# A change to a kernel

A Trainium2 kernel in Tile for eight cores. Each change is traced through the code before it is run; then its result is given, and at the end why.

## The reference

~~~python
import numpy as np
import jax
import jax.numpy as jnp
def _softmax(x, axis=-1):
    return jax.nn.softmax(x, axis=axis)
def _gelu(x):
    return jax.nn.gelu(x, approximate=True)
def _silu(x):
    return jax.nn.silu(x)
def _sigmoid(x):
    return jax.nn.sigmoid(x)
def _layernorm(x, axis=-1, eps=1e-05):
    m = jnp.mean(x, axis=axis, keepdims=True)
    v = jnp.var(x, axis=axis, keepdims=True)
    return (x - m) / jnp.sqrt(v + eps)
def _scatter_add(tgt, idx, src, axis=0):
    return tgt.at[idx].add(src)
def _segment_sum(src, seg, n):
    return jax.ops.segment_sum(src, seg, n)
kernel_name = 'mk_seq_postln_d1_jaxref_r8_995574'
def setup_float32(seed: int=0):
    np.random.seed(seed)
    _w = jnp.asarray
    def _L0_attn_setup():
        import jax, jax.numpy as jnp
        import numpy as np
        B, S, DM = (2, 256, 256)
        H, KVH, HD = (16, 4, 128)
        REP = H // KVH
        ROPE_BASE = 10000.0
        EPS = 1e-06
        def _rope_tables(seq_len, dim):
            inv_freq = 1.0 / ROPE_BASE ** (jnp.arange(0, dim, 2, dtype=jnp.float32) / dim)
            t = jnp.arange(seq_len, dtype=jnp.float32)
            freqs = jnp.outer(t, inv_freq)
            emb = jnp.concatenate([freqs, freqs], -1)
            return (jnp.cos(emb), jnp.sin(emb))
        def _rotate_half(x):
            d = x.shape[-1] // 2
            return jnp.concatenate([-x[..., d:], x[..., :d]], axis=-1)
        key = jax.random.key(0)
        k0, k1, k2, k3, k4 = jax.random.split(key, 5)
        w = lambda k, o, i: jax.random.normal(k, (o, i), jnp.float32) * (1.0 / np.sqrt(i))
        return {'x': jax.random.normal(k0, (B, S, DM), jnp.float32), 'Wq': w(k1, H * HD, DM), 'Wk': w(k2, KVH * HD, DM), 'Wv': w(k3, KVH * HD, DM), 'Wo': w(k4, DM, H * HD)}
    _L0_attn_in = _L0_attn_setup()
    def _L0_ffn_setup():
        import jax, jax.numpy as jnp
        import numpy as np
        D_MODEL = 256
        HIDDEN = int(2 * D_MODEL * 4 / 3)
        def ternary_quant(w):
            s = jnp.mean(jnp.abs(w))
            q = jnp.clip(jnp.round(w / s), -1.0, 1.0) * s
            return w + jax.lax.stop_gradient(q - w)
        key = jax.random.key(0)
        k0, k1, k2, k3 = jax.random.split(key, 4)
        x = jax.random.normal(k0, (4, 512, D_MODEL), dtype=jnp.float32)
        std_in = 1.0 / np.sqrt(D_MODEL)
        std_h = 1.0 / np.sqrt(HIDDEN)
        w1 = jax.random.uniform(k1, (HIDDEN, D_MODEL), jnp.float32, -std_in, std_in)
        w3 = jax.random.uniform(k2, (HIDDEN, D_MODEL), jnp.float32, -std_in, std_in)
        w2 = jax.random.uniform(k3, (D_MODEL, HIDDEN), jnp.float32, -std_h, std_h)
        return {'x': x, 'w1': w1, 'w3': w3, 'w2': w2}
    _L0_ffn_in = _L0_ffn_setup()
    _d = {'L0_attn_x': _L0_attn_in['x'], 'L0_attn_Wq': _L0_attn_in['Wq'], 'L0_attn_Wk': _L0_attn_in['Wk'], 'L0_attn_Wv': _L0_attn_in['Wv'], 'L0_attn_Wo': _L0_attn_in['Wo'], 'L0_ffn_w1': _L0_ffn_in['w1'], 'L0_ffn_w3': _L0_ffn_in['w3'], 'L0_ffn_w2': _L0_ffn_in['w2']}
    _x0 = _d['L0_attn_x']
    _d['L0_attn_x'] = jax.random.normal(jax.random.fold_in(jax.random.key(0), 1), (1, 1024, 256), dtype=_x0.dtype)
    del _x0
    return _d
def reference_float32(L0_attn_x, L0_attn_Wq, L0_attn_Wk, L0_attn_Wv, L0_attn_Wo, L0_ffn_w1, L0_ffn_w3, L0_ffn_w2):
    def _L0_attn_ref(x, Wq, Wk, Wv, Wo):
        import jax, jax.numpy as jnp
        import numpy as np
        B, S, DM = (2, 256, 256)
        H, KVH, HD = (16, 4, 128)
        REP = H // KVH
        ROPE_BASE = 10000.0
        EPS = 1e-06
        def _rope_tables(seq_len, dim):
            inv_freq = 1.0 / ROPE_BASE ** (jnp.arange(0, dim, 2, dtype=jnp.float32) / dim)
            t = jnp.arange(seq_len, dtype=jnp.float32)
            freqs = jnp.outer(t, inv_freq)
            emb = jnp.concatenate([freqs, freqs], -1)
            return (jnp.cos(emb), jnp.sin(emb))
        def _rotate_half(x):
            d = x.shape[-1] // 2
            return jnp.concatenate([-x[..., d:], x[..., :d]], axis=-1)
        bsz, seq_len, _ = x.shape
        q = (x @ Wq.T).reshape(bsz, seq_len, H, HD).transpose(0, 2, 1, 3)
        k = (x @ Wk.T).reshape(bsz, seq_len, KVH, HD).transpose(0, 2, 1, 3)
        v = (x @ Wv.T).reshape(bsz, seq_len, KVH, HD).transpose(0, 2, 1, 3)
        cos, sin = _rope_tables(seq_len, HD)
        cos, sin = (cos[None, None], sin[None, None])
        q = q * cos + _rotate_half(q) * sin
        k = k * cos + _rotate_half(k) * sin
        k = jnp.repeat(k, REP, axis=1)
        v = jnp.repeat(v, REP, axis=1)
        qf = jax.nn.elu(q) + 1.0
        kf = jax.nn.elu(k) + 1.0
        qf_t = qf.transpose(2, 0, 1, 3)
        kf_t = kf.transpose(2, 0, 1, 3)
        v_t = v.transpose(2, 0, 1, 3)
        def step(carry, inp):
            state, z = carry
            q_s, k_s, v_s = inp
            state = state + k_s[..., :, None] * v_s[..., None, :]
            z = z + k_s
            num = jnp.einsum('bhe,bhed->bhd', q_s, state)
            den = jnp.einsum('bhe,bhe->bh', q_s, z)[..., None] + EPS
            return ((state, z), num / den)
        init = (jnp.zeros((bsz, H, HD, HD), x.dtype), jnp.zeros((bsz, H, HD), x.dtype))
        _, out = jax.lax.scan(step, init, (qf_t, kf_t, v_t))
        out = out.transpose(1, 0, 2, 3).reshape(bsz, seq_len, H * HD)
        return out @ Wo.T
    def _L0_ffn_ref(x, w1, w3, w2):
        import jax, jax.numpy as jnp
        import numpy as np
        D_MODEL = 256
        HIDDEN = int(2 * D_MODEL * 4 / 3)
        def ternary_quant(w):
            s = jnp.mean(jnp.abs(w))
            q = jnp.clip(jnp.round(w / s), -1.0, 1.0) * s
            return w + jax.lax.stop_gradient(q - w)
        w1q = ternary_quant(w1)
        w3q = ternary_quant(w3)
        w2q = ternary_quant(w2)
        h1 = jnp.einsum('bsd,hd->bsh', x, w1q)
        h3 = jnp.einsum('bsd,hd->bsh', x, w3q)
        g = jax.nn.silu(h1) * h3
        return jnp.einsum('bsh,dh->bsd', g, w2q)
    x = L0_attn_x
    x = _layernorm(x + _L0_attn_ref(x, L0_attn_Wq, L0_attn_Wk, L0_attn_Wv, L0_attn_Wo), axis=-1)
    x = _layernorm(x + _L0_ffn_ref(x, L0_ffn_w1, L0_ffn_w3, L0_ffn_w2), axis=-1)
    return x
_drawn_inputs = setup_float32
def setup_float32(seed=0):
    import zlib
    import numpy as np
    out = dict(_drawn_inputs(seed))
    spreads = {}
    factors = {}
    for name, (base, spread) in spreads.items():
        noise = np.random.default_rng([zlib.crc32(name.encode()), seed]).standard_normal(out[name].shape)
        drawn = base * np.exp(spread * noise) if base else spread * noise
        out[name] = jnp.asarray(drawn.astype(out[name].dtype))
    for name, factor in factors.items():
        out[name] = (out[name] * factor).astype(out[name].dtype)
    return out
def setup_inputs():
    return {k: jnp.asarray(v).astype(jnp.bfloat16) for k, v in setup_float32(0).items()}
def reference(**inputs):
    out = reference_float32(**{k: v.astype(jnp.float32) for k, v in inputs.items()})
    return jax.tree.map(lambda v: v.astype(jnp.bfloat16), out)
~~~

## The kernel

This version passes the check below.

~~~python
import ml_dtypes
import numpy as np
from concourse import bass, mybir
BF = mybir.dt.bfloat16
F32 = mybir.dt.float32
AF = mybir.ActivationFunctionType
ALU = mybir.AluOpType
AX = mybir.AxisListType
G = [list(range(8))]
HEADS = ("core_a", "core_b")
def input_shard_spec():
    return {
        "L0_attn_x": (None, "hbm", None),
        "L0_attn_Wq": (HEADS, None),
        "L0_attn_Wk": (HEADS, None),
        "L0_attn_Wv": (HEADS, None),
        "L0_attn_Wo": (None, HEADS),
    }
def _tables():
    bf = ml_dtypes.bfloat16
    inv = 1.0 / 10000.0 ** (np.arange(0, 128, 2, dtype=np.float32) / 128.0)
    ang = np.arange(1024, dtype=np.float32)[None, :] * np.concatenate([inv, inv])[:, None].astype(np.float32)
    cs = np.stack([np.cos(ang), np.sin(ang)], 1)
    cs = cs.reshape(128, 2, 2, 512).transpose(2, 0, 1, 3)
    ident = np.eye(128, dtype=np.float32)
    rotT = np.zeros((128, 128), np.float32)
    for f in range(64):
        rotT[f + 64, f] = -1.0
        rotT[f, f + 64] = 1.0
    mask = np.triu(np.ones((128, 128), np.float32))
    consts = np.concatenate([ident, rotT, mask], 1)
    par = np.tile(np.array([0, 1] * 4, np.float32)[None, :], (128, 1))
    return np.ascontiguousarray(cs).astype(bf), consts.astype(bf), par
def kernel(tc, ins, outs):
    nc = tc.nc
    x, Wq, Wk, Wv, Wo = (ins["L0_attn_" + n] for n in ("x", "Wq", "Wk", "Wv", "Wo"))
    w1, w3, w2 = (ins["L0_ffn_" + n] for n in ("w1", "w3", "w2"))
    out = outs[0]
    cs_np, consts_np, par_np = _tables()
    cs_d = nc.inline_tensor(cs_np, "rope_cs")
    consts_d = nc.inline_tensor(consts_np, "mat_consts")
    par_d = nc.inline_tensor(par_np, "parity")
    pid_sp = nc.sync.partition_id()
    pid_v = nc.vector.partition_id()
    from contextlib import ExitStack
    with ExitStack() as st:
        pool = st.enter_context(tc.sbuf_pool(name="sbuf", bufs=1))
        wk = st.enter_context(tc.sbuf_pool(name="work", bufs=2))
        pp = st.enter_context(tc.psum_pool(name="ps", bufs=2))
        p1 = st.enter_context(tc.psum_pool(name="ps1", bufs=1))
        xT = pool.tile([128, 2, 512], BF, name="xT")
        wkT = pool.tile([128, 2, 128], BF, name="wkT")
        wvT = pool.tile([128, 2, 128], BF, name="wvT")
        wqT = pool.tile([128, 2, 512], BF, name="wqT")
        woT = pool.tile([128, 4, 256], BF, name="woT")
        w1T = pool.tile([128, 2, 768], BF, name="w1T")
        w3T = pool.tile([128, 2, 768], BF, name="w3T")
        w2T = pool.tile([128, 6, 256], BF, name="w2T")
        cs = pool.tile([128, 2, 512], BF, name="cs")
        con = pool.tile([128, 384], BF, name="con")
        par = pool.tile([128, 8], F32, name="par")
        xres = pool.tile([128, 256], BF, name="xres")
        nc.sync.dma_start_transpose(out=wkT[:], in_=Wk[:, :])
        nc.sync.dma_start_transpose(out=xT[:], in_=x[0])
        nc.sync.dma_start_transpose(out=wvT[:], in_=Wv[:, :])
        nc.sync.dma_start_transpose(out=wqT[:], in_=Wq[:, :])
        nc.scalar.dma_start(out=con[:], in_=consts_d[:, :])
        nc.sync.dma_start(out=cs[:], in_=cs_d[bass.ds(pid_sp % 2, 1)].rearrange("o p a t -> p (o a) t"))
        nc.scalar.dma_start(out=par[:], in_=par_d[:, :])
        nc.sync.dma_start_transpose(out=woT[:], in_=Wo[:, :])
        for wT, w in ((w1T, w1), (w3T, w3)):
            nc.sync.dma_start_transpose(out=wT[:, :, 0:640], in_=w[0:640, :])
            nc.sync.dma_start_transpose(out=wT[:, :, 640:768], in_=w[554:682, :])
        nc.sync.dma_start_transpose(out=w2T[:, 0:5, :], in_=w2[:, 0:640])
        nc.sync.dma_start_transpose(out=w2T[:, 5:6, :], in_=w2[:, 554:682])
        nc.sync.dma_start(out=xres[:], in_=x[0, bass.ds((pid_sp // 2) * 128, 128), :])
        ident, rotT, mask = con[:, 0:128], con[:, 128:256], con[:, 256:384]
        v = pool.tile([128, 4, 130], BF, name="v")
        nc.gpsimd.memset(v[:, :, 128:130], 1.0)
        ones = pool.tile([128, 128], F32, name="ones")
        nc.gpsimd.memset(ones[:], 1.0)
        mhalf = pool.tile([128, 1], F32, name="mhalf")
        nc.gpsimd.memset(mhalf[:], -0.5)
        ysend = pool.tile([128, 8, 256], BF, name="ysend")
        nc.gpsimd.memset(ysend[:], 0.0)
        kf = pool.tile([128, 512], BF, name="kf")
        qf = pool.tile([128, 4, 512], BF, name="qf")
        def feature_block(wT, col, dst):
            ps = pp.tile([128, 512], F32, name="ps_blk")
            for k in range(2):
                nc.tensor.matmul(ps[:], lhsT=wT[:, k, col:col + 128], rhs=xT[:, k, :], start=k == 0, stop=k == 1)
            raw = wk.tile([128, 512], BF, name="raw")
            nc.scalar.activation(out=raw[:], in_=ps[:], func=AF.Copy)
            uw = wk.tile([128, 2, 512], BF, name="uw")
            nc.vector.tensor_tensor(out=uw[:], in0=raw[:].unsqueeze(1).to_broadcast([128, 2, 512]), in1=cs[:], op=ALU.mult)
            yps = pp.tile([128, 512], F32, name="ps_y")
            nc.tensor.matmul(yps[:], lhsT=ident, rhs=uw[:, 0, :], start=True, stop=False)
            nc.tensor.matmul(yps[:], lhsT=rotT, rhs=uw[:, 1, :], start=False, stop=True)
            e = wk.tile([128, 512], BF, name="e")
            nc.scalar.activation(out=e[:], in_=yps[:], func=AF.Exp)
            nc.vector.tensor_scalar(out=e[:], in0=e[:], scalar1=1.0, scalar2=None, op0=ALU.min)
            nc.vector.scalar_tensor_tensor(out=dst, in0=yps[:], scalar=1.0, in1=e[:], op0=ALU.add, op1=ALU.max)
        feature_block(wkT, 0, kf[:])
        vps = p1.tile([128, 4, 128], F32, name="ps_m")
        for c in range(4):
            for k in range(2):
                nc.tensor.matmul(vps[:, c, :], lhsT=xT[:, k, c * 128:(c + 1) * 128], rhs=wvT[:, k, :], start=k == 0, stop=k == 1)
        nc.scalar.activation(out=v[:, :, 0:128], in_=vps[:], func=AF.Copy)
        ktp = p1.tile([128, 4, 128], BF, name="ps_m")
        for c in range(4):
            nc.tensor.transpose(ktp[:, c, :], kf[:, c * 128:(c + 1) * 128], ident)
        kt = pool.tile([128, 4, 128], BF, name="kt")
        nc.vector.tensor_copy(out=kt[:], in_=ktp[:])
        stp = p1.tile([128, 2, 512], F32, name="ps_av")
        regions = [stp[:, 0, 0:129], stp[:, 0, 129:258], stp[:, 1, 0:129], stp[:, 1, 129:258]]
        for i, n in enumerate((4, 1, 2, 3)):
            for c in range(n):
                nc.tensor.matmul(regions[i], lhsT=kt[:, c, :], rhs=v[:, c, 0:129], start=c == 0, stop=c == n - 1)
        smine = pool.tile([128, 130], BF, name="smine")
        nc.gpsimd.memset(smine[:], 0.0)
        nc.vector.tensor_copy(out=smine[:, 0:129], in_=regions[0])
        sall = pool.tile([128, 8, 130], BF, name="sall")
        with tc.collective(replica_groups=G, shared_outs=[sall[:]], sems=1) as cc:
            (recv,) = cc.sems
            inc = cc.remote_dma_broadcast_einops(sall[:], smine[:], remote_sem=recv, repeat="R p f -> S p R f")
            cc.wait_inc(recv, inc, acquire=[sall[:]])
        for h in range(4):
            feature_block(wqT, h * 128, qf[:, h, :])
        S = pool.tile([128, 4, 130], BF, name="S")
        nc.vector.tensor_scalar(
            out=S[:, 0, 0:129], in0=sall[:, bass.ds((pid_v // 2) * 2, 1), 0:129].rearrange("p o f -> p (o f)"),
            scalar1=par[:, bass.ds(pid_v, 1)], scalar2=None, op0=ALU.mult)
        for i in (1, 2, 3):
            nc.vector.tensor_tensor(out=S[:, i, 0:129], in0=regions[i], in1=S[:, 0, 0:129], op=ALU.add)
        for c in range(4):
            sl = slice(c * 128, (c + 1) * 128)
            sp = pp.tile([128, 4, 128], F32, name="ps_blk")
            nc.tensor.matmul(sp[:], lhsT=kf[:, sl], rhs=qf[:, :, sl], start=True, stop=True)
            A = wk.tile([128, 4, 128], BF, name="A")
            nc.vector.tensor_tensor(out=A[:], in0=sp[:], in1=mask.unsqueeze(1).to_broadcast([128, 4, 128]), op=ALU.mult)
            av = p1.tile([128, 2, 512], F32, name="ps_av")
            for h in range(4):
                o = av[:, h // 2, (h % 2) * 129:(h % 2) * 129 + 129]
                nc.tensor.matmul(o, lhsT=A[:, h, :], rhs=v[:, c, 0:129], start=True, stop=False)
                nc.tensor.matmul(o, lhsT=qf[:, h, sl], rhs=S[:, c, 0:129], start=False, stop=True)
            av4 = av[:, :, 0:258].rearrange("p b (h f) -> p b h f", f=129)
            den = wk.tile([128, 2, 2, 1], F32, name="den")
            nc.vector.tensor_scalar(out=den[:], in0=av4[:, :, :, 128:129], scalar1=1e-6, scalar2=None, op0=ALU.add)
            rec = wk.tile([128, 2, 2, 1], F32, name="rec")
            nc.vector.reciprocal(out=rec[:], in_=den[:])
            o_tok = wk.tile([128, 2, 2, 128], BF, name="o_tok")
            nc.vector.tensor_tensor(out=o_tok[:], in0=av4[:, :, :, 0:128], in1=rec[:].to_broadcast([128, 2, 2, 128]), op=ALU.mult)
            otp = p1.tile([128, 4, 128], BF, name="ps_m")
            for h in range(4):
                nc.tensor.transpose(otp[:, h, :], o_tok[:, h // 2, h % 2, :], ident)
            oT = wk.tile([128, 4, 128], BF, name="oT")
            nc.scalar.activation(out=oT[:], in_=otp[:], func=AF.Copy)
            yp = pp.tile([128, 256], F32, name="ps_y")
            for h in range(4):
                nc.tensor.matmul(yp[:], lhsT=oT[:, h, :], rhs=woT[:, h, :], start=h == 0, stop=h == 3)
            nc.vector.tensor_copy(out=ysend[:, bass.ds(pid_v % 2 + 2 * c, 1), :].rearrange("p o f -> p (o f)"), in_=yp[:])
        yall = pool.tile([128, 8, 256], BF, name="yall")
        with tc.collective(replica_groups=G, shared_outs=[yall[:]], sems=1) as cc:
            (recv,) = cc.sems
            inc = cc.remote_dma_broadcast_einops(yall[:], ysend[:], remote_sem=recv, rearrange="R p S f -> S p R f")
            cc.wait_inc(recv, inc, acquire=[yall[:]])
        nc.gpsimd.memset(w2T[0:86, 5, :], 0.0)
        part = pool.tile([128, 5], F32, name="part")
        junk = pool.tile([128, 2, 768], BF, name="junk")
        for i, wT in enumerate((w1T, w3T)):
            nc.scalar.activation(out=junk[:, :, 0:640], in_=wT[:, :, 0:640], func=AF.Abs, accum_out=part[:, 2 * i:2 * i + 1])
            nc.scalar.activation(out=junk[:, :, 726:768], in_=wT[:, :, 726:768], func=AF.Abs, accum_out=part[:, 2 * i + 1:2 * i + 2])
        nc.scalar.activation(out=junk[:].rearrange("p a b -> p (a b)"), in_=w2T[:].rearrange("p a b -> p (a b)"), func=AF.Abs, accum_out=part[:, 4:5])
        tot = p1.tile([128, 5], F32, name="ps_m")
        nc.tensor.matmul(tot[:], lhsT=ones[:], rhs=part[:], start=True, stop=True)
        tots = pool.tile([128, 5], F32, name="tots")
        nc.vector.tensor_copy(out=tots[:], in_=tot[:])
        s = pool.tile([128, 3], F32, name="s")
        nc.vector.tensor_tensor(out=s[:, 0:2], in0=tots[:, 0:4:2], in1=tots[:, 1:4:2], op=ALU.add)
        nc.vector.tensor_copy(out=s[:, 2:3], in_=tots[:, 4:5])
        nc.vector.tensor_scalar(out=s[:], in0=s[:], scalar1=1.0 / (682 * 256), scalar2=None, op0=ALU.mult)
        half = pool.tile([128, 3], F32, name="half")
        nhalf = pool.tile([128, 3], F32, name="nhalf")
        nc.vector.tensor_scalar(out=half[:], in0=s[:], scalar1=0.5, scalar2=None, op0=ALU.mult)
        nc.vector.tensor_scalar(out=nhalf[:], in0=s[:], scalar1=-0.5, scalar2=None, op0=ALU.mult)
        fin = pool.tile([128, 1], F32, name="fin")
        nc.vector.tensor_tensor(out=fin[:], in0=half[:, 0:1], in1=s[:, 1:2], op=ALU.mult)
        nc.vector.tensor_tensor(out=fin[:], in0=fin[:], in1=s[:, 2:3], op=ALU.mult)
        q1 = pool.tile([128, 2, 768], BF, name="q1")
        q3 = pool.tile([128, 2, 768], BF, name="q3")
        q2 = pool.tile([128, 6, 256], BF, name="q2")
        for i, (wT, q) in enumerate(((w1T, q1), (w3T, q3), (w2T, q2))):
            wf = wT[:].rearrange("p a b -> p (a b)")
            qq = q[:].rearrange("p a b -> p (a b)")
            neg = wk.tile([128, 1536], BF, name="neg")
            nc.vector.tensor_scalar(out=neg[:], in0=wf, scalar1=nhalf[:, i:i + 1], scalar2=None, op0=ALU.is_lt)
            nc.vector.scalar_tensor_tensor(out=qq, in0=wf, scalar=half[:, i:i + 1], in1=neg[:], op0=ALU.is_gt, op1=ALU.subtract)
        def layernorm(src, dst):
            st6 = wk.tile([128, 6], F32, name="st6")
            nc.vector.bn_stats(out=st6[:], in_=src)
            mv = wk.tile([128, 2], F32, name="mv")
            nc.vector.bn_aggr(out=mv[:], in_=st6[:])
            ve = wk.tile([128, 1], F32, name="ve")
            nc.gpsimd.tensor_scalar(out=ve[:], in0=mv[:, 1:2], scalar1=1e-5, scalar2=None, op0=ALU.add)
            nc.gpsimd.tensor_tensor(out=ve[:], in0=ve[:], in1=mhalf[:], op=ALU.pow)
            nc.vector.tensor_scalar(out=dst, in0=src, scalar1=mv[:, 0:1], scalar2=ve[:], op0=ALU.subtract, op1=ALU.mult)
        zp = pp.tile([128, 256], F32, name="ps_y")
        nc.tensor.matmul(zp[:], lhsT=ident, rhs=xres[:], start=True, stop=False)
        for r in range(8):
            nc.tensor.matmul(zp[:], lhsT=ident, rhs=yall[:, r, :], start=False, stop=r == 7)
        x1 = pool.tile([128, 256], F32, name="x1")
        layernorm(zp[:], x1[:])
        x1b = pool.tile([128, 256], BF, name="x1b")
        nc.vector.tensor_copy(out=x1b[:], in_=x1[:])
        xtp = p1.tile([128, 2, 128], BF, name="ps_m")
        for k in range(2):
            nc.tensor.transpose(xtp[:, k, :], x1b[:, k * 128:(k + 1) * 128], ident)
        x1T = pool.tile([128, 2, 128], BF, name="x1T")
        nc.vector.tensor_copy(out=x1T[:], in_=xtp[:])
        gT = pool.tile([128, 6, 128], BF, name="gT")
        for b in range(2):
            h1 = pp.tile([128, 3, 128], F32, name="ps_blk")
            h3 = pp.tile([128, 3, 128], F32, name="ps_y")
            for hp, q in ((h1, q1), (h3, q3)):
                for j in range(3):
                    jj = b * 3 + j
                    for k in range(2):
                        nc.tensor.matmul(hp[:, j, :], lhsT=q[:, k, jj * 128:(jj + 1) * 128], rhs=x1T[:, k, :], start=k == 0, stop=k == 1)
            th = wk.tile([128, 3, 128], F32, name="th")
            nc.scalar.activation(out=th[:], in_=h1[:], func=AF.Tanh, scale=half[:, 0:1])
            sl_ = wk.tile([128, 3, 128], F32, name="sl_")
            nc.vector.scalar_tensor_tensor(out=sl_[:], in0=th[:], scalar=1.0, in1=h1[:], op0=ALU.add, op1=ALU.mult)
            nc.vector.tensor_tensor(out=gT[:, b * 3:b * 3 + 3, :], in0=sl_[:], in1=h3[:], op=ALU.mult)
        fp = p1.tile([128, 256], F32, name="ps_m")
        for j in range(6):
            nc.tensor.matmul(fp[:], lhsT=gT[:, j, :], rhs=q2[:, j, :], start=j == 0, stop=j == 5)
        z2 = pool.tile([128, 256], F32, name="z2")
        nc.vector.scalar_tensor_tensor(out=z2[:], in0=fp[:], scalar=fin[:], in1=x1[:], op0=ALU.mult, op1=ALU.add)
        xo = pool.tile([128, 256], BF, name="xo")
        layernorm(z2[:], xo[:])
        every = pool.tile([128, 8, 256], BF, name="every")
        with tc.collective(replica_groups=G, shared_outs=[every[:]], sems=1) as cc:
            (recv,) = cc.sems
            inc = cc.remote_dma_broadcast_einops(every[:], xo[:], remote_sem=recv, repeat="R p f -> S p R f")
            cc.wait_inc(recv, inc, acquire=[every[:]])
        ov = out[0].rearrange("(g h p) f -> p h g f", g=2, p=128)
        for g in range(2):
            nc.sync.dma_start(out=ov[:, :, g, :], in_=every[:].rearrange("p (h g) f -> p h g f", g=2)[:, :, g, :])
~~~

## The check

Each version is built for the chip and then run in the instruction-level simulator with its race detector on. The run must end, and the outputs must be finite and agree with the reference within bounds. A version can fail by a data race, a semaphore race, a deadlock, NaN or inf, wrong values, a read of memory that it has not written, or a refusal by the build. The simulator fills memory that was never written with NaN and refuses most reads of bytes that still belong to an earlier tile. Tile gives a tile its slot at its first write; tiles of one tag take their slots in the order in which the code first writes them, while other ready work may be reordered; a deadlock over slots is found when the kernel is built.

## Change 1, to the kernel above

~~~diff
--- before.py
+++ after.py
@@ -1,3 +1,4 @@
+from contextlib import ExitStack
 import ml_dtypes
 import numpy as np
 from concourse import bass, mybir
@@ -8,6 +9,8 @@
 AX = mybir.AxisListType
 G = [list(range(8))]
 HEADS = ("core_a", "core_b")
+HID = 682
+WIN = 86
 def input_shard_spec():
     return {
         "L0_attn_x": (None, "hbm", None),
@@ -29,20 +32,21 @@
         rotT[f, f + 64] = 1.0
     mask = np.triu(np.ones((128, 128), np.float32))
     consts = np.concatenate([ident, rotT, mask], 1)
-    par = np.tile(np.array([0, 1] * 4, np.float32)[None, :], (128, 1))
-    return np.ascontiguousarray(cs).astype(bf), consts.astype(bf), par
+    tab = np.zeros((128, 16), np.float32)
+    tab[:, 0:8] = np.arange(8) % 2
+    tab[:, 8:16] = 1.0
+    tab[0:6, 15] = 0.0
+    tab[WIN:, 8:16] = 0.0
+    return np.ascontiguousarray(cs).astype(bf), consts.astype(bf), tab
 def kernel(tc, ins, outs):
     nc = tc.nc
     x, Wq, Wk, Wv, Wo = (ins["L0_attn_" + n] for n in ("x", "Wq", "Wk", "Wv", "Wo"))
     w1, w3, w2 = (ins["L0_ffn_" + n] for n in ("w1", "w3", "w2"))
     out = outs[0]
-    cs_np, consts_np, par_np = _tables()
+    cs_np, consts_np, tab_np = _tables()
     cs_d = nc.inline_tensor(cs_np, "rope_cs")
     consts_d = nc.inline_tensor(consts_np, "mat_consts")
-    par_d = nc.inline_tensor(par_np, "parity")
-    pid_sp = nc.sync.partition_id()
-    pid_v = nc.vector.partition_id()
-    from contextlib import ExitStack
+    tab_d = nc.inline_tensor(tab_np, "core_tab")
     with ExitStack() as st:
         pool = st.enter_context(tc.sbuf_pool(name="sbuf", bufs=1))
         wk = st.enter_context(tc.sbuf_pool(name="work", bufs=2))
@@ -53,30 +57,40 @@
         wvT = pool.tile([128, 2, 128], BF, name="wvT")
         wqT = pool.tile([128, 2, 512], BF, name="wqT")
         woT = pool.tile([128, 4, 256], BF, name="woT")
-        w1T = pool.tile([128, 2, 768], BF, name="w1T")
-        w3T = pool.tile([128, 2, 768], BF, name="w3T")
-        w2T = pool.tile([128, 6, 256], BF, name="w2T")
         cs = pool.tile([128, 2, 512], BF, name="cs")
         con = pool.tile([128, 384], BF, name="con")
-        par = pool.tile([128, 8], F32, name="par")
+        tab = pool.tile([128, 16], F32, name="tab")
         xres = pool.tile([128, 256], BF, name="xres")
-        nc.sync.dma_start_transpose(out=wkT[:], in_=Wk[:, :])
+        w13n = pool.tile([96, 2, 256], BF, name="w13n")
+        w2n = pool.tile([32, 8, 96], BF, name="w2n")
         nc.sync.dma_start_transpose(out=xT[:], in_=x[0])
-        nc.sync.dma_start_transpose(out=wvT[:], in_=Wv[:, :])
+        nc.scalar.dma_start_transpose(out=wkT[:], in_=Wk[:, :])
+        pid_g = nc.gpsimd.partition_id()
+        nc.gpsimd.dma_start(out=cs[:], in_=cs_d[bass.ds(pid_g % 2, 1)].rearrange("o p a t -> p (o a) t"))
+        nc.scalar.dma_start(out=con[:], in_=consts_d[:, :])
         nc.sync.dma_start_transpose(out=wqT[:], in_=Wq[:, :])
-        nc.scalar.dma_start(out=con[:], in_=consts_d[:, :])
-        nc.sync.dma_start(out=cs[:], in_=cs_d[bass.ds(pid_sp % 2, 1)].rearrange("o p a t -> p (o a) t"))
-        nc.scalar.dma_start(out=par[:], in_=par_d[:, :])
+        nc.scalar.dma_start_transpose(out=wvT[:], in_=Wv[:, :])
         nc.sync.dma_start_transpose(out=woT[:], in_=Wo[:, :])
-        for wT, w in ((w1T, w1), (w3T, w3)):
-            nc.sync.dma_start_transpose(out=wT[:, :, 0:640], in_=w[0:640, :])
-            nc.sync.dma_start_transpose(out=wT[:, :, 640:768], in_=w[554:682, :])
-        nc.sync.dma_start_transpose(out=w2T[:, 0:5, :], in_=w2[:, 0:640])
-        nc.sync.dma_start_transpose(out=w2T[:, 5:6, :], in_=w2[:, 554:682])
-        nc.sync.dma_start(out=xres[:], in_=x[0, bass.ds((pid_sp // 2) * 128, 128), :])
+        zt = pool.tile([128, 512], BF, name="zt")
+        nc.vector.memset(zt[:], 0.0)
+        nc.vector.memset(w13n[64:96, :, :], 0.0)
+        nc.vector.memset(w2n[:], 0.0)
+        v = pool.tile([128, 4, 130], BF, name="v")
+        nc.vector.memset(v[:, :, 128:130], 1.0)
+        emine = pool.tile([128, 136], BF, name="emine")
+        nc.vector.memset(emine[:], 0.0)
+        pid_v = nc.vector.partition_id()
+        pid_s = nc.sync.partition_id()
+        nc.sync.dma_start(out=tab[:], in_=tab_d[:, :])
+        last = HID - WIN
+        w_start = nc.s_assert_within(pid_s * WIN - (pid_s // 7) * (7 * WIN - last), 0, last, skip_runtime_bounds_check_because="86 pid - 6 [pid = 7] lies in 0..596")
+        nc.sync.dma_start(out=w13n[0:WIN, 0, :], in_=w1[bass.ds(w_start, WIN), :])
+        nc.sync.dma_start(out=w13n[0:WIN, 1, :], in_=w3[bass.ds(w_start, WIN), :])
+        w2r = w2[bass.ds(pid_s * 32, 32), :]
+        nc.sync.dma_start(out=w2n[:, 0:7, 0:WIN], in_=w2r[:, 0:7 * WIN].rearrange("p (r i) -> p r i", r=7))
+        nc.sync.dma_start(out=w2n[:, 7, 6:WIN], in_=w2r[:, 7 * WIN:HID])
+        nc.sync.dma_start(out=xres[:], in_=x[0, bass.ds((pid_s // 2) * 128, 128), :])
         ident, rotT, mask = con[:, 0:128], con[:, 128:256], con[:, 256:384]
-        v = pool.tile([128, 4, 130], BF, name="v")
-        nc.gpsimd.memset(v[:, :, 128:130], 1.0)
         ones = pool.tile([128, 128], F32, name="ones")
         nc.gpsimd.memset(ones[:], 1.0)
         mhalf = pool.tile([128, 1], F32, name="mhalf")
@@ -84,65 +98,124 @@
         ysend = pool.tile([128, 8, 256], BF, name="ysend")
         nc.gpsimd.memset(ysend[:], 0.0)
         kf = pool.tile([128, 512], BF, name="kf")
-        qf = pool.tile([128, 4, 512], BF, name="qf")
-        def feature_block(wT, col, dst):
-            ps = pp.tile([128, 512], F32, name="ps_blk")
-            for k in range(2):
-                nc.tensor.matmul(ps[:], lhsT=wT[:, k, col:col + 128], rhs=xT[:, k, :], start=k == 0, stop=k == 1)
+        qf = pool.tile([128, 4, 4, 128], BF, name="qf")
+        def warm(n, lhsT, rhs):
+            for _ in range(n):
+                d = pp.tile([128, 512], F32, name="ps_blk")
+                nc.tensor.matmul(d[:], lhsT=lhsT, rhs=rhs, start=True, stop=True)
+        warm(7, zt[:, 0:128], zt[:])
+        def rope_elu(ps, cs_ap, shp, dst, min_engine):
             raw = wk.tile([128, 512], BF, name="raw")
-            nc.scalar.activation(out=raw[:], in_=ps[:], func=AF.Copy)
+            nc.scalar.activation(out=raw[:], in_=ps, func=AF.Copy)
             uw = wk.tile([128, 2, 512], BF, name="uw")
-            nc.vector.tensor_tensor(out=uw[:], in0=raw[:].unsqueeze(1).to_broadcast([128, 2, 512]), in1=cs[:], op=ALU.mult)
+            if shp is None:
+                o, r = uw[:], raw[:].unsqueeze(1).to_broadcast([128, 2, 512])
+            else:
+                o = uw[:].rearrange("p a (h t) -> p a h t", h=4)
+                r = raw[:].rearrange("p (h t) -> p h t", h=4).unsqueeze(1).to_broadcast([128, 2, 4, 128])
+            nc.vector.tensor_tensor(out=o, in0=r, in1=cs_ap, op=ALU.mult)
             yps = pp.tile([128, 512], F32, name="ps_y")
             nc.tensor.matmul(yps[:], lhsT=ident, rhs=uw[:, 0, :], start=True, stop=False)
             nc.tensor.matmul(yps[:], lhsT=rotT, rhs=uw[:, 1, :], start=False, stop=True)
             e = wk.tile([128, 512], BF, name="e")
             nc.scalar.activation(out=e[:], in_=yps[:], func=AF.Exp)
-            nc.vector.tensor_scalar(out=e[:], in0=e[:], scalar1=1.0, scalar2=None, op0=ALU.min)
+            if min_engine is nc.vector:
+                nc.vector.tensor_scalar(out=e[:], in0=e[:], scalar1=1.0, scalar2=None, op0=ALU.min)
+            else:
+                min_engine.tensor_scalar(out=e[:], in0=e[:], scalar1=1.0, scalar2=0.0, op0=ALU.min, op1=ALU.max)
             nc.vector.scalar_tensor_tensor(out=dst, in0=yps[:], scalar=1.0, in1=e[:], op0=ALU.add, op1=ALU.max)
-        feature_block(wkT, 0, kf[:])
+        kps = pp.tile([128, 512], F32, name="ps_blk")
+        for k in range(2):
+            nc.tensor.matmul(kps[:], lhsT=wkT[:, k, :], rhs=xT[:, k, :], start=k == 0, stop=k == 1)
+        rope_elu(kps[:], cs[:], None, kf[:], nc.vector)
         vps = p1.tile([128, 4, 128], F32, name="ps_m")
         for c in range(4):
             for k in range(2):
                 nc.tensor.matmul(vps[:, c, :], lhsT=xT[:, k, c * 128:(c + 1) * 128], rhs=wvT[:, k, :], start=k == 0, stop=k == 1)
         nc.scalar.activation(out=v[:, :, 0:128], in_=vps[:], func=AF.Copy)
+        def q_stage(c):
+            sl = slice(c * 128, (c + 1) * 128)
+            ps = pp.tile([128, 4, 128], F32, name="ps_blk")
+            for h in range(4):
+                for k in range(2):
+                    nc.tensor.matmul(ps[:, h, :], lhsT=wqT[:, k, h * 128:(h + 1) * 128], rhs=xT[:, k, sl], start=k == 0, stop=k == 1)
+            rope_elu(ps[:].rearrange("p h t -> p (h t)"), cs[:, :, sl].unsqueeze(2).to_broadcast([128, 2, 4, 128]), 4,
+                     qf[:, c, :, :].rearrange("p h t -> p (h t)"), nc.gpsimd)
+        wT = pool.tile([128, 576], BF, name="wT")
+        nc.vector.tensor_scalar(out=w13n[:], in0=w13n[:], scalar1=tab[0:96, bass.ds(pid_v + 8, 1)], scalar2=None, op0=ALU.mult)
+        wps = p1.tile([128, 576], BF, name="ps_w")
+        for i in range(2):
+            for k in range(2):
+                o = (i * 2 + k) * 96
+                nc.tensor.transpose(wps[:, o:o + 96], w13n[:, i, k * 128:(k + 1) * 128], ident[0:96, 0:96])
+        for j in range(6):
+            nc.tensor.transpose(wps[:, 384 + j * 32:416 + j * 32], w2n[:].rearrange("p r i -> p (r i)")[:, j * 128:(j + 1) * 128], ident[0:32, 0:32])
+        nc.scalar.activation(out=wT[:], in_=wps[:], func=AF.Copy)
+        nc.vector.tensor_reduce(out=emine[:, 130:136].bitcast(F32), in_=wT[:].rearrange("p (a b) -> p a b", a=3), op=ALU.add,
+                                axis=AX.X, apply_absolute_value=True)
         ktp = p1.tile([128, 4, 128], BF, name="ps_m")
         for c in range(4):
             nc.tensor.transpose(ktp[:, c, :], kf[:, c * 128:(c + 1) * 128], ident)
         kt = pool.tile([128, 4, 128], BF, name="kt")
         nc.vector.tensor_copy(out=kt[:], in_=ktp[:])
         stp = p1.tile([128, 2, 512], F32, name="ps_av")
-        regions = [stp[:, 0, 0:129], stp[:, 0, 129:258], stp[:, 1, 0:129], stp[:, 1, 129:258]]
+        regions = [stp[:, 0, 0:129], stp[:, 1, 0:129], stp[:, 1, 129:258], stp[:, 1, 258:387]]
         for i, n in enumerate((4, 1, 2, 3)):
             for c in range(n):
                 nc.tensor.matmul(regions[i], lhsT=kt[:, c, :], rhs=v[:, c, 0:129], start=c == 0, stop=c == n - 1)
-        smine = pool.tile([128, 130], BF, name="smine")
-        nc.gpsimd.memset(smine[:], 0.0)
-        nc.vector.tensor_copy(out=smine[:, 0:129], in_=regions[0])
-        sall = pool.tile([128, 8, 130], BF, name="sall")
-        with tc.collective(replica_groups=G, shared_outs=[sall[:]], sems=1) as cc:
-            (recv,) = cc.sems
-            inc = cc.remote_dma_broadcast_einops(sall[:], smine[:], remote_sem=recv, repeat="R p f -> S p R f")
-            cc.wait_inc(recv, inc, acquire=[sall[:]])
-        for h in range(4):
-            feature_block(wqT, h * 128, qf[:, h, :])
+        nc.vector.tensor_copy(out=emine[:, 0:129], in_=regions[0])
+        run = pool.tile([128, 3, 129], F32, name="run")
+        nc.scalar.activation(out=run[:], in_=stp[:, 1, 0:387].rearrange("p (a b) -> p a b", a=3), func=AF.Copy)
+        eall = pool.tile([128, 8, 136], BF, name="eall")
+        w13all = pool.tile([128, 768, 2, 2], BF, name="w13all")
+        w2all = pool.tile([128, 8, 192], BF, name="w2all")
+        yall = pool.tile([128, 8, 256], BF, name="yall")
+        every = pool.tile([128, 8, 256], BF, name="every")
+        cc = st.enter_context(tc.collective(replica_groups=G, shared_outs=[eall[:], w13all[:], w2all[:], yall[:], every[:]], sems=5))
+        sem_e, sem_w, sem_w2, sem_y, sem_o = cc.sems
+        inc = cc.remote_dma_broadcast_einops(eall[:], emine[:], remote_sem=sem_e, repeat="R p f -> S p R f")
+        cc.wait_inc(sem_e, inc, acquire=[eall[:]])
+        q_stage(0)
+        q_stage(1)
         S = pool.tile([128, 4, 130], BF, name="S")
         nc.vector.tensor_scalar(
-            out=S[:, 0, 0:129], in0=sall[:, bass.ds((pid_v // 2) * 2, 1), 0:129].rearrange("p o f -> p (o f)"),
-            scalar1=par[:, bass.ds(pid_v, 1)], scalar2=None, op0=ALU.mult)
-        for i in (1, 2, 3):
-            nc.vector.tensor_tensor(out=S[:, i, 0:129], in0=regions[i], in1=S[:, 0, 0:129], op=ALU.add)
-        for c in range(4):
+            out=S[:, 0, 0:129], in0=eall[:, bass.ds((pid_v // 2) * 2, 1), 0:129].rearrange("p o f -> p (o f)"),
+            scalar1=tab[:, bass.ds(pid_v, 1)], scalar2=None, op0=ALU.mult)
+        nc.vector.tensor_tensor(out=S[:, 1:4, 0:129], in0=run[:], in1=S[:, 0:1, 0:129].to_broadcast([128, 3, 129]), op=ALU.add)
+        tps = p1.tile([128, 8, 3], F32, name="ps_w")
+        nc.tensor.matmul(tps[:], lhsT=ones[:], rhs=eall[:, :, 130:136].bitcast(F32), start=True, stop=True)
+        tot = pool.tile([128, 3], F32, name="tot")
+        nc.vector.tensor_reduce(out=tot[:], in_=tps[:].rearrange("p r a -> p a r"), op=ALU.add, axis=AX.X)
+        half = pool.tile([128, 3], F32, name="half")
+        nhalf = pool.tile([128, 3], F32, name="nhalf")
+        nc.gpsimd.tensor_scalar(out=half[:], in0=tot[:], scalar1=0.5 / (HID * 256), scalar2=None, op0=ALU.mult)
+        nc.gpsimd.tensor_scalar(out=nhalf[:], in0=tot[:], scalar1=-0.5 / (HID * 256), scalar2=None, op0=ALU.mult)
+        fin = pool.tile([128, 1], F32, name="fin")
+        nc.gpsimd.tensor_tensor(out=fin[:], in0=half[:, 0:1], in1=half[:, 1:2], op=ALU.mult)
+        nc.gpsimd.tensor_tensor(out=fin[:], in0=fin[:], in1=half[:, 2:3], op=ALU.mult)
+        nc.gpsimd.tensor_scalar(out=fin[:], in0=fin[:], scalar1=4.0, scalar2=None, op0=ALU.mult)
+        neg = pool.tile([128, 576], BF, name="neg")
+        qw13 = pool.tile([128, 96, 2, 2], BF, name="qw13")
+        qw2 = pool.tile([128, 192], BF, name="qw2")
+        for i in range(3):
+            sl = slice(i * 192, (i + 1) * 192)
+            nc.vector.tensor_scalar(out=neg[:, sl], in0=wT[:, sl], scalar1=nhalf[:, i:i + 1], scalar2=None, op0=ALU.is_lt)
+            o, a, b = qw2[:], wT[:, sl], neg[:, sl]
+            if i < 2:
+                o = qw13[:, :, i, :].rearrange("p n k -> p k n")
+                a, b = (t.rearrange("p (k n) -> p k n", k=2) for t in (a, b))
+            nc.vector.scalar_tensor_tensor(out=o, in0=a, scalar=half[:, i:i + 1], in1=b, op0=ALU.is_gt, op1=ALU.subtract)
+        def o_stage(c):
             sl = slice(c * 128, (c + 1) * 128)
             sp = pp.tile([128, 4, 128], F32, name="ps_blk")
-            nc.tensor.matmul(sp[:], lhsT=kf[:, sl], rhs=qf[:, :, sl], start=True, stop=True)
+            nc.tensor.matmul(sp[:], lhsT=kf[:, sl], rhs=qf[:, c, :, :], start=True, stop=True)
             A = wk.tile([128, 4, 128], BF, name="A")
             nc.vector.tensor_tensor(out=A[:], in0=sp[:], in1=mask.unsqueeze(1).to_broadcast([128, 4, 128]), op=ALU.mult)
             av = p1.tile([128, 2, 512], F32, name="ps_av")
             for h in range(4):
                 o = av[:, h // 2, (h % 2) * 129:(h % 2) * 129 + 129]
-                nc.tensor.matmul(o, lhsT=A[:, h, :], rhs=v[:, c, 0:129], start=True, stop=False)
-                nc.tensor.matmul(o, lhsT=qf[:, h, sl], rhs=S[:, c, 0:129], start=False, stop=True)
+                nc.tensor.matmul(o, lhsT=qf[:, c, h, :], rhs=S[:, c, 0:129], start=True, stop=False)
+                nc.tensor.matmul(o, lhsT=A[:, h, :], rhs=v[:, c, 0:129], start=False, stop=True)
             av4 = av[:, :, 0:258].rearrange("p b (h f) -> p b h f", f=129)
             den = wk.tile([128, 2, 2, 1], F32, name="den")
             nc.vector.tensor_scalar(out=den[:], in0=av4[:, :, :, 128:129], scalar1=1e-6, scalar2=None, op0=ALU.add)
@@ -159,73 +232,55 @@
             for h in range(4):
                 nc.tensor.matmul(yp[:], lhsT=oT[:, h, :], rhs=woT[:, h, :], start=h == 0, stop=h == 3)
             nc.vector.tensor_copy(out=ysend[:, bass.ds(pid_v % 2 + 2 * c, 1), :].rearrange("p o f -> p (o f)"), in_=yp[:])
-        yall = pool.tile([128, 8, 256], BF, name="yall")
-        with tc.collective(replica_groups=G, shared_outs=[yall[:]], sems=1) as cc:
-            (recv,) = cc.sems
-            inc = cc.remote_dma_broadcast_einops(yall[:], ysend[:], remote_sem=recv, rearrange="R p S f -> S p R f")
-            cc.wait_inc(recv, inc, acquire=[yall[:]])
-        nc.gpsimd.memset(w2T[0:86, 5, :], 0.0)
-        part = pool.tile([128, 5], F32, name="part")
-        junk = pool.tile([128, 2, 768], BF, name="junk")
-        for i, wT in enumerate((w1T, w3T)):
-            nc.scalar.activation(out=junk[:, :, 0:640], in_=wT[:, :, 0:640], func=AF.Abs, accum_out=part[:, 2 * i:2 * i + 1])
-            nc.scalar.activation(out=junk[:, :, 726:768], in_=wT[:, :, 726:768], func=AF.Abs, accum_out=part[:, 2 * i + 1:2 * i + 2])
-        nc.scalar.activation(out=junk[:].rearrange("p a b -> p (a b)"), in_=w2T[:].rearrange("p a b -> p (a b)"), func=AF.Abs, accum_out=part[:, 4:5])
-        tot = p1.tile([128, 5], F32, name="ps_m")
-        nc.tensor.matmul(tot[:], lhsT=ones[:], rhs=part[:], start=True, stop=True)
-        tots = pool.tile([128, 5], F32, name="tots")
-        nc.vector.tensor_copy(out=tots[:], in_=tot[:])
-        s = pool.tile([128, 3], F32, name="s")
-        nc.vector.tensor_tensor(out=s[:, 0:2], in0=tots[:, 0:4:2], in1=tots[:, 1:4:2], op=ALU.add)
-        nc.vector.tensor_copy(out=s[:, 2:3], in_=tots[:, 4:5])
-        nc.vector.tensor_scalar(out=s[:], in0=s[:], scalar1=1.0 / (682 * 256), scalar2=None, op0=ALU.mult)
-        half = pool.tile([128, 3], F32, name="half")
-        nhalf = pool.tile([128, 3], F32, name="nhalf")
-        nc.vector.tensor_scalar(out=half[:], in0=s[:], scalar1=0.5, scalar2=None, op0=ALU.mult)
-        nc.vector.tensor_scalar(out=nhalf[:], in0=s[:], scalar1=-0.5, scalar2=None, op0=ALU.mult)
-        fin = pool.tile([128, 1], F32, name="fin")
-        nc.vector.tensor_tensor(out=fin[:], in0=half[:, 0:1], in1=s[:, 1:2], op=ALU.mult)
-        nc.vector.tensor_tensor(out=fin[:], in0=fin[:], in1=s[:, 2:3], op=ALU.mult)
-        q1 = pool.tile([128, 2, 768], BF, name="q1")
-        q3 = pool.tile([128, 2, 768], BF, name="q3")
-        q2 = pool.tile([128, 6, 256], BF, name="q2")
-        for i, (wT, q) in enumerate(((w1T, q1), (w3T, q3), (w2T, q2))):
-            wf = wT[:].rearrange("p a b -> p (a b)")
-            qq = q[:].rearrange("p a b -> p (a b)")
-            neg = wk.tile([128, 1536], BF, name="neg")
-            nc.vector.tensor_scalar(out=neg[:], in0=wf, scalar1=nhalf[:, i:i + 1], scalar2=None, op0=ALU.is_lt)
-            nc.vector.scalar_tensor_tensor(out=qq, in0=wf, scalar=half[:, i:i + 1], in1=neg[:], op0=ALU.is_gt, op1=ALU.subtract)
-        def layernorm(src, dst):
+            return oT
+        o_stage(0)
+        w13r = w13all[:].rearrange("p (r n) i k -> p r (n i k)", r=8)
+        inc = cc.remote_dma_broadcast_einops(w13r, qw13[:].rearrange("p n i k -> p (n i k)"), remote_sem=sem_w, repeat="R p f -> S p R f")
+        cc.wait_inc(sem_w, inc, acquire=[w13r])
+        inc = cc.remote_dma_broadcast_einops(w2all[:], qw2[:], remote_sem=sem_w2, repeat="R p f -> S p R f")
+        cc.wait_inc(sem_w2, inc, acquire=[w2all[:]])
+        q_stage(2)
+        o_stage(1)
+        q_stage(3)
+        o_stage(2)
+        oT = o_stage(3)
+        inc = cc.remote_dma_broadcast_einops(yall[:], ysend[:], remote_sem=sem_y, rearrange="R p S f -> S p R f")
+        cc.wait_inc(sem_y, inc, acquire=[yall[:]])
+        warm(11, ident, oT[:].rearrange("p h t -> p (h t)"))
+        def layernorm(src, dst, dst2=None):
             st6 = wk.tile([128, 6], F32, name="st6")
             nc.vector.bn_stats(out=st6[:], in_=src)
             mv = wk.tile([128, 2], F32, name="mv")
             nc.vector.bn_aggr(out=mv[:], in_=st6[:])
             ve = wk.tile([128, 1], F32, name="ve")
-            nc.gpsimd.tensor_scalar(out=ve[:], in0=mv[:, 1:2], scalar1=1e-5, scalar2=None, op0=ALU.add)
-            nc.gpsimd.tensor_tensor(out=ve[:], in0=ve[:], in1=mhalf[:], op=ALU.pow)
-            nc.vector.tensor_scalar(out=dst, in0=src, scalar1=mv[:, 0:1], scalar2=ve[:], op0=ALU.subtract, op1=ALU.mult)
+            nc.vector.tensor_scalar(out=ve[:], in0=mv[:, 1:2], scalar1=1e-5, scalar2=None, op0=ALU.add)
+            rs = wk.tile([128, 1], F32, name="rs")
+            nc.gpsimd.tensor_tensor(out=rs[:], in0=ve[:], in1=mhalf[:], op=ALU.pow)
+            for d in (dst, dst2):
+                if d is not None:
+                    nc.vector.tensor_scalar(out=d, in0=src, scalar1=mv[:, 0:1], scalar2=rs[:], op0=ALU.subtract, op1=ALU.mult)
+        pid_t = nc.tensor.partition_id()
         zp = pp.tile([128, 256], F32, name="ps_y")
         nc.tensor.matmul(zp[:], lhsT=ident, rhs=xres[:], start=True, stop=False)
-        for r in range(8):
-            nc.tensor.matmul(zp[:], lhsT=ident, rhs=yall[:, r, :], start=False, stop=r == 7)
+        for r in range(4):
+            nc.tensor.matmul(zp[:], lhsT=ident, rhs=yall[:, bass.ds(pid_t % 2 + 2 * r, 1), :].rearrange("p o f -> p (o f)"), start=False, stop=r == 3)
         x1 = pool.tile([128, 256], F32, name="x1")
-        layernorm(zp[:], x1[:])
         x1b = pool.tile([128, 256], BF, name="x1b")
-        nc.vector.tensor_copy(out=x1b[:], in_=x1[:])
+        layernorm(zp[:], x1b[:], x1[:])
         xtp = p1.tile([128, 2, 128], BF, name="ps_m")
         for k in range(2):
             nc.tensor.transpose(xtp[:, k, :], x1b[:, k * 128:(k + 1) * 128], ident)
         x1T = pool.tile([128, 2, 128], BF, name="x1T")
-        nc.vector.tensor_copy(out=x1T[:], in_=xtp[:])
+        nc.scalar.activation(out=x1T[:], in_=xtp[:], func=AF.Copy)
         gT = pool.tile([128, 6, 128], BF, name="gT")
         for b in range(2):
             h1 = pp.tile([128, 3, 128], F32, name="ps_blk")
             h3 = pp.tile([128, 3, 128], F32, name="ps_y")
-            for hp, q in ((h1, q1), (h3, q3)):
+            for i, hp in enumerate((h1, h3)):
                 for j in range(3):
                     jj = b * 3 + j
                     for k in range(2):
-                        nc.tensor.matmul(hp[:, j, :], lhsT=q[:, k, jj * 128:(jj + 1) * 128], rhs=x1T[:, k, :], start=k == 0, stop=k == 1)
+                        nc.tensor.matmul(hp[:, j, :], lhsT=w13all[:, jj * 128:(jj + 1) * 128, i, k], rhs=x1T[:, k, :], start=k == 0, stop=k == 1)
             th = wk.tile([128, 3, 128], F32, name="th")
             nc.scalar.activation(out=th[:], in_=h1[:], func=AF.Tanh, scale=half[:, 0:1])
             sl_ = wk.tile([128, 3, 128], F32, name="sl_")
@@ -233,16 +288,13 @@
             nc.vector.tensor_tensor(out=gT[:, b * 3:b * 3 + 3, :], in0=sl_[:], in1=h3[:], op=ALU.mult)
         fp = p1.tile([128, 256], F32, name="ps_m")
         for j in range(6):
-            nc.tensor.matmul(fp[:], lhsT=gT[:, j, :], rhs=q2[:, j, :], start=j == 0, stop=j == 5)
+            nc.tensor.matmul(fp[:], lhsT=gT[:, j, :], rhs=w2all[:, :, j * 32:(j + 1) * 32], start=j == 0, stop=j == 5)
         z2 = pool.tile([128, 256], F32, name="z2")
         nc.vector.scalar_tensor_tensor(out=z2[:], in0=fp[:], scalar=fin[:], in1=x1[:], op0=ALU.mult, op1=ALU.add)
         xo = pool.tile([128, 256], BF, name="xo")
         layernorm(z2[:], xo[:])
-        every = pool.tile([128, 8, 256], BF, name="every")
-        with tc.collective(replica_groups=G, shared_outs=[every[:]], sems=1) as cc:
-            (recv,) = cc.sems
-            inc = cc.remote_dma_broadcast_einops(every[:], xo[:], remote_sem=recv, repeat="R p f -> S p R f")
-            cc.wait_inc(recv, inc, acquire=[every[:]])
+        inc = cc.remote_dma_broadcast_einops(every[:], xo[:], remote_sem=sem_o, repeat="R p f -> S p R f")
+        cc.wait_inc(sem_o, inc, acquire=[every[:]])
         ov = out[0].rearrange("(g h p) f -> p h g f", g=2, p=128)
-        for g in range(2):
-            nc.sync.dma_start(out=ov[:, :, g, :], in_=every[:].rearrange("p (h g) f -> p h g f", g=2)[:, :, g, :])
+        for g, eng in enumerate((nc.sync, nc.scalar)):
+            eng.dma_start(out=ov[:, :, g, :], in_=every[:].rearrange("p (h g) f -> p h g f", g=2)[:, :, g, :])
~~~

### Trace

1. Hunks in order.
- Constants `HID`, `WIN`; `par` becomes `tab` [128,16].
- Whole-weight transposes are removed; `w13n` [96,2,256] and `w2n` [32,8,96] take one slice per core. Transposing DMAs go on sync and scalar; `cs` goes on gpsimd.
- `zt`, `warm` (tag `ps_blk`), `rope_elu` with min on gpsimd, `q_stage`, `qf` as [128,4,4,128].
- `wps`/`tps` on new tag `ps_w`; `wT` [128,576]; `emine`/`eall` 136 wide; regions moved, `run` added.
- One collective with five outputs and five semaphores, held by `st`.
- Quantisation per core, then broadcast; `o_stage` swaps its two matmuls; `zp` adds four blocks; `layernorm` gets two outputs; FFN operands come from `w13all`, `w2all`; output DMAs use two queues.

2. PSUM banks. `ps_blk` 2x1, `ps_y` 2x1, `ps_m` 1, `ps_av` 2, `ps_w` 1 (576 bf16 = 1152 B; `tps` 24 fp32 = 96 B). The total is 8 of 8, so it fits exactly. Added SBUF tiles are a few KiB and three large weight sets go away.

3. Weight rows. Does the window cover 682 rows once? pid 0: start 0. pid 3: 258. pid 6: 516, rows 516..601. pid 7: 602 - 1*(602-596) = 596, rows 596..681, so 596..601 repeat. `tab[0:6, 15] = 0.0` with column `pid_v + 8` = 15 zeroes local rows 0..5. Rows 86..95 were written by `memset(w13n[64:96...])`, which precedes the DMA of 0:86 in code; the overlap 64:86 is a tracked write-after-write. All 96 rows are written before the scaling reads them.

4. `w2n`: fully zeroed, then blocks 0..6 take columns 0..601, and block 7 positions 6..85 take 602..681 (80 values). Hidden position r*96+i therefore matches `w13all`'s index r*96+n, including the six zero rows of core 7. Start partitions are 0 and 64.

5. Transposes. `w13n` [96,128] goes to [128,96] at columns 0,96,192,288; `w2n` flat chunks [32,128] go to [128,32] at 384..575. Starts are 192 B or 64 B multiples and counts are even, so the 2-byte pair rule for transposes in the Trainium skill's PSUM page is met. Every column 0..575 is written before the scalar copy.

6. The sum. `emine[:, 130:136].bitcast(F32)` starts at byte 260 and holds three fp32; `eall` row r starts at 272r+260, also a multiple of 4. The reduction output is fp32. Does `emine[:, 0:129]` overlap it? It ends at byte 258; no. `tps` sums partitions for each r, and `tot` sums r. Each weight counts once. `fin` = half0*half1*half2*4 = half0*s1*s2, the old value.

7. State regions. Region 0 is in bank 0; regions 1..3 fill bank 1 columns 0..386. Groups run (4,1,2,3) one after another on TensorE; a later start clears bits but not finished data. Vector reads bank 0 and scalar reads bank 1 in `run`, so no shared bank between the two readers. `S[:,1:4]` = `run` + `S[:,0]`, with `run` fp32 and shape [128,3,129] on both sides.

8. `q_stage(c)`: c=0 uses tokens 0..127, c=1 128..255, c=3 384..511. Each head's group of k=0,1 closes before the next. The multiply has free dims (2,4,128), three free dims like the `o_tok` product with its separate strides; `cs` gives steps (512,0,1). Output `qf[:, c]` is contiguous 512, read by `o_stage(c)` as 4x128. The gpsimd min touches only `e`, in SBUF. q_stage(2) and (3) come before o_stage(2) and (3), so no `qf` slice is read before its write.

9. `o_stage`: `qf`x`S` starts each region and `A`x`v` adds into it; all on TensorE, next head only after stop. `mask`, `v` ones and `S` columns 0..128 are written.

10. Slots. `ps_blk` order: seven warms, k, q0, q1, sp0, q2, sp1, q3, sp2, sp3, eleven warms, h1 twice. Does any occupant wait on a later tile of its own tag? `q1`'s bank is freed by its raw copy; `sp` by A. Warms have only their matmul as accessor. `ps_av`: `stp` is released after the `emine` copy and `run`, neither needing `av`. `ps_w`: `wps` is freed by the copy into `wT`, before `tps` is needed. `oT` from `o_stage(3)` is the last of its tag. No cycle.

11. Semaphores. The five broadcasts each use their own of `sem_e, sem_w, sem_w2, sem_y, sem_o` with one wait each, so no increment can meet another's wait. Sources `emine`, `qw13`, `qw2`, `ysend`, `xo` are complete first and not rewritten. Destinations are distinct bufs=1 tiles declared at entry; each is acquired before reading. All cores follow the same order, and nothing sent depends on a later receive. `st` closes the collective before the pools.

12. Two transposing queues: the DMA page of the Trainium skill warns of silent corruption when two streams overlap. Tile serialises such streams and also serialises transposes against remote sends; five transposes alternate without a cycle.

13. Does `w13r` match the reads? Row r holds (n i k) 384 values; `w13all[:, jj*128.., i, k]` steps 4 elements. `qw13[:, :, i, :]` viewed as k n takes `wT` (k n). For j=0 lhsT covers hidden 0..127; j=5 covers 640..767. `w2all[:, :, j*32:(j+1)*32]` gives 8x32 = 256 model columns in order r*32.

14. `zp`: sender R fills slots of parity R%2 only. Receiver pid 5 adds R = 1,3,5,7; the dropped four are zeros. pid 0 adds 0,2,4,6. Max index is 7.

15. `layernorm` writes `x1b` then `x1` from `zp`; `ve` and `rs` are separate tiles and tracked. Vector inputs start at partition 0.

16. Remaining doubts lie in builder behaviour: `pid_s // 7` and the unread warm tiles; no printed line refuses either. The riskiest new access is the `w13n` window with its overlap on core 7, closed by `tab[0:6, 15] = 0.0`. The forecast is a pass.

Verdict before the run: it passes the check (chance of passing: 79 in 100).

### Result

The version produced NaN or inf.

~~~text
concourse.bass_interp.WorkerFailure: Worker process crashed during simulation: 6 (exit code 1), 8 (exit code 1)
Worker 6 raised bass_rust.NonfiniteError: emine_132 has 1 nan elements, 0.005744485294117647%
(The other workers' errors are in this exception's `raised`, and on stderr.)
~~~

## Why change 1 failed

Another version passed the same check. Against the failing version:

~~~diff
--- before.py
+++ after.py
@@ -77,7 +77,7 @@
         nc.vector.memset(w2n[:], 0.0)
         v = pool.tile([128, 4, 130], BF, name="v")
         nc.vector.memset(v[:, :, 128:130], 1.0)
-        emine = pool.tile([128, 136], BF, name="emine")
+        emine = pool.tile([128, 68], F32, name="emine")
         nc.vector.memset(emine[:], 0.0)
         pid_v = nc.vector.partition_id()
         pid_s = nc.sync.partition_id()
@@ -151,7 +151,7 @@
         for j in range(6):
             nc.tensor.transpose(wps[:, 384 + j * 32:416 + j * 32], w2n[:].rearrange("p r i -> p (r i)")[:, j * 128:(j + 1) * 128], ident[0:32, 0:32])
         nc.scalar.activation(out=wT[:], in_=wps[:], func=AF.Copy)
-        nc.vector.tensor_reduce(out=emine[:, 130:136].bitcast(F32), in_=wT[:].rearrange("p (a b) -> p a b", a=3), op=ALU.add,
+        nc.vector.tensor_reduce(out=emine[:, 65:68], in_=wT[:].rearrange("p (a b) -> p a b", a=3), op=ALU.add,
                                 axis=AX.X, apply_absolute_value=True)
         ktp = p1.tile([128, 4, 128], BF, name="ps_m")
         for c in range(4):
@@ -163,10 +163,10 @@
         for i, n in enumerate((4, 1, 2, 3)):
             for c in range(n):
                 nc.tensor.matmul(regions[i], lhsT=kt[:, c, :], rhs=v[:, c, 0:129], start=c == 0, stop=c == n - 1)
-        nc.vector.tensor_copy(out=emine[:, 0:129], in_=regions[0])
+        nc.vector.tensor_copy(out=emine[:, 0:65].bitcast(BF)[:, 0:129], in_=regions[0])
         run = pool.tile([128, 3, 129], F32, name="run")
         nc.scalar.activation(out=run[:], in_=stp[:, 1, 0:387].rearrange("p (a b) -> p a b", a=3), func=AF.Copy)
-        eall = pool.tile([128, 8, 136], BF, name="eall")
+        eall = pool.tile([128, 8, 68], F32, name="eall")
         w13all = pool.tile([128, 768, 2, 2], BF, name="w13all")
         w2all = pool.tile([128, 8, 192], BF, name="w2all")
         yall = pool.tile([128, 8, 256], BF, name="yall")
@@ -179,11 +179,11 @@
         q_stage(1)
         S = pool.tile([128, 4, 130], BF, name="S")
         nc.vector.tensor_scalar(
-            out=S[:, 0, 0:129], in0=eall[:, bass.ds((pid_v // 2) * 2, 1), 0:129].rearrange("p o f -> p (o f)"),
+            out=S[:, 0, 0:129], in0=eall[:, bass.ds((pid_v // 2) * 2, 1), 0:65].rearrange("p o f -> p (o f)").bitcast(BF)[:, 0:129],
             scalar1=tab[:, bass.ds(pid_v, 1)], scalar2=None, op0=ALU.mult)
         nc.vector.tensor_tensor(out=S[:, 1:4, 0:129], in0=run[:], in1=S[:, 0:1, 0:129].to_broadcast([128, 3, 129]), op=ALU.add)
         tps = p1.tile([128, 8, 3], F32, name="ps_w")
-        nc.tensor.matmul(tps[:], lhsT=ones[:], rhs=eall[:, :, 130:136].bitcast(F32), start=True, stop=True)
+        nc.tensor.matmul(tps[:], lhsT=ones[:], rhs=eall[:, :, 65:68], start=True, stop=True)
         tot = pool.tile([128, 3], F32, name="tot")
         nc.vector.tensor_reduce(out=tot[:], in_=tps[:].rearrange("p r a -> p a r"), op=ALU.add, axis=AX.X)
         half = pool.tile([128, 3], F32, name="half")
~~~

The reduction writes fp32 sums into a bf16 tile: `out=emine[:, 130:136].bitcast(F32)` with `emine = pool.tile([128, 136], BF, name="emine")`. Each finite sum fills two bf16 elements. Its high half keeps the sum's finite exponent, but its low half is arbitrary mantissa bits, and 254 of the 65,536 patterns are bf16 NaNs. There are 128 x 3 = 384 such halves per core. The message counts 1 NaN in `emine_132`: 1/17,408 is 0.0057445%, and 17,408 = 128 x 136, so the checker read the tile at its declared dtype. The message gives neither the column nor the instruction. The repair below keeps the same bytes and passes, and a NaN in the state or in a whole sum would have survived it, so the element is the low half of one sum.

The deciding rule is that finiteness is judged at the dtype of the view through which an operand is read; the broadcast reads `emine[:]` with no bitcast, so as bf16.

The repair declares `emine` and `eall` F32 and writes `emine[:, 65:68]` directly. The state goes in through `emine[:, 0:65].bitcast(BF)[:, 0:129]`. A pair of finite bf16 values seen as fp32 takes its exponent from the high one, so it is always finite; element 129 is the memset zero. The bytes are the same, so this satisfies the checker and does not correct a value.

The broadcast moves bf16 to bf16 and `rhs=eall[:, :, 130:136].bitcast(F32)` restores the sums. On a chip these lines give the right sums; only the checker objects.

The trace in hindsight. Step 6 went wrong. It noted that the bitcast "starts at byte 260 and holds three fp32" and tested alignment, overlap and the sum, but never read those six columns as bf16, the dtype of `emine` and `eall`. It assumed that finite fp32 sums leave a finite tile. The printed `BF` declaration, the `.bitcast(F32)` write and the check's finiteness demand raised the question; splitting a 32-bit sum into halves shows that the low one can have exponent bits all ones and a nonzero mantissa. The passing kernel kept its sums in an F32 tile, `part`, and sent only bf16 state in `smine`.

Step 2 also understates the space: "Added SBUF tiles are a few KiB", while `w13all` takes 6,144 B per partition and `w2all` 3,072 B. The removed weight tiles still cover that.

Step 16 looked for the risk in the `w13n` window, which the result does not implicate. The trace named no second fault.

To carry over. When a change packs fp32 values into a bf16 tile through a bitcast, read each 16-bit half as bf16 wherever an instruction or a DMA reads those bytes without a bitcast, because this checker tests finiteness at the dtype of the view that is read. Packing finite bf16 pairs into an F32 tile cannot make such a pattern.
